# Graph convolutions around cross-attention and GEGLU transformer layers on batched graphs

A Trainium2 kernel in Tile, and a series of changes to it. Each change is traced through the code, then its result is given.

The kernel counts edges into eight dense blocks `C` with one-hot matmuls over 128 edge tiles, and recounts them in `count_any` under `tc.If(unsorted > 0)` when an edge falls outside its window. It then runs L layers of cross-attention and GEGLU on `hall`, and a second aggregation writes `out`. Most large products use seven half-size multiplications, with sums formed on VectorE, GpSimd and in PSUM. Large operands rotate through 36 `slot` buffers, half-size tiles through ten `t512` buffers and matmul outputs through eight `bank` buffers, while `graph` holds the counting tiles until `graph.close()`. Tile places the semaphores from the tile accesses and hands out slots at first writes, in code order within each tag.

## The inputs

The reference program's inputs, by name, type and shape:

~~~text
x: float32 [1024, 512]
src: int32 [16384]
dst: int32 [16384]
L0_gnn_cond: float32 [16, 256, 512]
L0_gnn_bn_w: float32 [512]
L0_gnn_bn_b: float32 [512]
L0_gnn_gcn_in_w: float32 [512, 512]
L0_gnn_gcn_in_b: float32 [512]
L0_gnn_gcn_out_w: float32 [512, 512]
L0_gnn_gcn_out_b: float32 [512]
L0_gnn_Wq: float32 [4, 512, 512]
L0_gnn_Wk: float32 [4, 512, 512]
L0_gnn_Wv: float32 [4, 512, 512]
L0_gnn_Wo: float32 [4, 512, 512]
L0_gnn_ln2_w: float32 [4, 512]
L0_gnn_ln2_b: float32 [4, 512]
L0_gnn_ln3_w: float32 [4, 512]
L0_gnn_ln3_b: float32 [4, 512]
L0_gnn_geglu_w: float32 [4, 512, 4096]
L0_gnn_geglu_b: float32 [4, 4096]
L0_gnn_ffo_w: float32 [4, 2048, 512]
L0_gnn_ffo_b: float32 [4, 512]
~~~

## The kernel

This version passes the check below.

~~~python
from contextlib import ExitStack
import concourse.bass as bass
import concourse.tile as tile
from concourse import mybir
from concourse.masks import make_identity
from concourse._compat import with_exitstack
F32 = mybir.dt.float32
F16 = mybir.dt.float16
BF16 = mybir.dt.bfloat16
I32 = mybir.dt.int32
AF = mybir.ActivationFunctionType
OP = mybir.AluOpType
AX = mybir.AxisListType
P = 128
EPS = 1e-5
RSQRT_SEED = float(0x5F3759DF)
@with_exitstack
def gnn_kernel(
    ctx: ExitStack,
    tc: tile.TileContext,
    x: bass.AP,
    src: bass.AP,
    dst: bass.AP,
    cond: bass.AP,
    bn_w: bass.AP,
    bn_b: bass.AP,
    gcn_in_w: bass.AP,
    gcn_in_b: bass.AP,
    gcn_out_w: bass.AP,
    gcn_out_b: bass.AP,
    Wq: bass.AP,
    Wk: bass.AP,
    Wv: bass.AP,
    Wo: bass.AP,
    ln2_w: bass.AP,
    ln2_b: bass.AP,
    ln3_w: bass.AP,
    ln3_b: bass.AP,
    geglu_w: bass.AP,
    geglu_b: bass.AP,
    ffo_w: bass.AP,
    ffo_b: bass.AP,
    out: bass.AP,
):
    nc = tc.nc
    N, D = x.shape
    E = src.shape[0]
    BS, M, DC = cond.shape
    L = Wq.shape[0]
    DFF = ffo_w.shape[1]
    H = 8
    DH = D // H
    NB = N // P
    KC = D // P
    HP = H // 2
    ET = E // P
    NPG = N // BS
    NG = NB
    R = DFF // D
    MB = M // P
    assert (D, DC, DH, NPG) == (512, 512, 64, 64) and M == 256
    const = ctx.enter_context(tc.tile_pool(name="const", bufs=1))
    slots = ctx.enter_context(tc.tile_pool(name="slots", bufs=36))
    work = ctx.enter_context(tc.tile_pool(name="work", bufs=10))
    hpool = ctx.enter_context(tc.tile_pool(name="hpool", bufs=1))
    rows = ctx.enter_context(tc.tile_pool(name="rows", bufs=2))
    small = ctx.enter_context(tc.tile_pool(name="small", bufs=4))
    dram = ctx.enter_context(tc.tile_pool(name="dram", bufs=1, space=bass.MemoryType.DRAM))
    psum = ctx.enter_context(tc.tile_pool(name="psum", bufs=8, space=bass.MemoryType.PSUM))
    def bank(name):
        return psum.tile([P, 512], F32, tag="bank", name=name)
    def t512(name, dtype=F32):
        return work.tile([P, 512], dtype, tag="t512", name=name)
    def slot(name):
        return slots.tile([P, 2, 512], F32, tag="slot", name=name)
    def slots_of(n, name):
        return [slot(f"{name}_{i}") for i in range(n)]
    def load_w(w2d, name):
        w = slots_of(2, name)
        for i in range(2):
            nc.sync.dma_start(
                w[i], w2d[2 * i * P:2 * (i + 1) * P, :].rearrange("(k p) f -> p k f", p=P)
            )
        return w
    def load_row(vec, offset, name):
        t = rows.tile([P, D], F32, tag="row", name=name)
        nc.sync.dma_start(
            t, bass.AP(tensor=vec.tensor, offset=vec.offset + offset, ap=[[0, P], [1, D]])
        )
        return t
    def four(t):
        return t.rearrange("p (a b) -> p a b", a=4)
    def rsqrt(var, name, eps=0.0):
        k = var.shape[1]
        def t(n, dtype=F32):
            return small.tile([P, k], dtype, tag=f"rs_{n}{k}", name=f"{n}_{name}",
                              bufs=4 if k == 1 else 2)
        v = t("v")
        nc.vector.tensor_scalar(v, var, float(eps), None, OP.add)
        half = t("half", I32)
        nc.vector.tensor_scalar(half, v.bitcast(I32), 1, None, OP.logical_shift_right)
        y = t("y")
        nc.vector.tensor_scalar(y.bitcast(I32), half, -1.0, RSQRT_SEED, OP.mult, OP.add)
        for i in range(3):
            a = t("a")
            nc.vector.scalar_tensor_tensor(a, y, -0.5, v, OP.mult, OP.mult)
            b = t("b")
            nc.vector.tensor_tensor(b, a, y, OP.mult)
            y2 = t("y")
            nc.vector.scalar_tensor_tensor(y2, b, 1.5, y, OP.add, OP.mult)
            y = y2
        return y
    def moments(xts, name):
        n = len(xts)
        mv = small.tile([P, 2 * n], F32, tag=f"mv{n}", name=f"mv_{name}", bufs=2)
        for i, xt in enumerate(xts):
            st = small.tile([P, 6], F32, tag="st", name=f"st_{name}_{i}")
            nc.vector.bn_stats(st, xt)
            nc.vector.bn_aggr(mv[:, 2 * i:2 * i + 2], st)
        return mv, rsqrt(mv.rearrange("p (n c) -> p n c", c=2)[:, :, 1], name, EPS)
    def scaled(xts, mv, rstd, name):
        xns = []
        for i, xt in enumerate(xts):
            xn = t512(f"xn_{name}_{i}")
            nc.vector.tensor_scalar(xn, xt, mv[:, 2 * i:2 * i + 1], rstd[:, i:i + 1],
                                    OP.subtract, OP.mult)
            xns.append(xn)
        return xns
    def normalised(xts, name):
        return scaled(xts, *moments(xts, name), name)
    def transposed(t, name):
        pt = bank(f"tr_{name}")
        for k in range(4):
            nc.tensor.transpose(pt[:, k * P:(k + 1) * P], t[:, k * P:(k + 1) * P], ident)
        return pt
    ident = const.tile([P, P], F32, name="ident")
    make_identity(nc, ident)
    ones = const.tile([P, 1], F32, name="ones")
    nc.vector.memset(ones, 1.0)
    cols = const.tile([P, 4 * L * KC + 2 * KC], F32, name="cols")
    gcols = const.tile([P, L * 2 * DFF // P], F32, name="gcols")
    dinv = const.tile([P, NB], F32, name="dinv")
    c_dram = dram.tile([NB, P, N], F32, name="c_dram")
    LN2W, LN2B, LN3W, LN3B = (i * L * KC for i in range(4))
    BNW = 4 * L * KC
    BNB = BNW + KC
    hall = hpool.tile([P, NB, D], F32, name="hall")
    h = [hall[:, nb, :] for nb in range(NB)]
    cond_dram = dram.tile([NG, P, 7 * 512], F32, name="cond_dram")
    def sums_of_b(t, b11, b12, b21, b22, t1, t2, t4, t_last=None):
        t.tensor_tensor(t1, b12, b11, OP.subtract)
        t.tensor_tensor(b12, b22, b12, OP.subtract)
        t.tensor_tensor(t2, b22, t1, OP.subtract)
        (t_last or t).tensor_tensor(t4, b21, t2, OP.subtract)
    def sums_of_a(t, a11, a12, a21, a22, s1, s2, s4):
        t.tensor_tensor(s1, a21, a22, OP.add)
        t.tensor_tensor(a21, a11, a21, OP.subtract)
        t.tensor_tensor(s2, s1, a11, OP.subtract)
        t.tensor_tensor(s4, a12, s2, OP.subtract)
    def halves_of(t):
        return t.rearrange("p (a b) -> p a b", a=2)
    def cond_blocks(t):
        b = [halves_of(t[i][:, j, :]) for i in range(4) for j in range(2)]
        return [b[0], b[1], b[3], b[6], b[4], b[5], b[2]]
    def prepare_cond(g):
        t = slots_of(4, f"ct_0_{g}")
        tiles = raw_conds.pop(g)
        for i, ctile in enumerate(tiles):
            pt = transposed(ctile, f"cond_{g}_{i}")
            r0 = (i % MB) * P
            to = t[i // MB].rearrange("p a (b c) -> p a b c", b=2)[:, :, :, r0:r0 + P]
            of = pt.rearrange("p (a b c) -> p a b c", a=2, b=2)
            if i % 2:
                nc.vector.tensor_copy(to, of)
            else:
                nc.scalar.copy(to, of)
        b = [t[i][:, j, :] for i in range(4) for j in range(2)]
        sums_of_b(nc.gpsimd, b[0], b[2], b[1], b[3], b[4], b[5], b[6])
        unsaved.append((g, t))
        return cond_blocks(t)
    unsaved, raw_conds = [], {}
    def fetch_cond(g):
        if g < NG:
            raw_conds[g] = [t512(f"cond_{g}_{i}") for i in range(2 * MB)]
            for i, ctile in enumerate(raw_conds[g]):
                nc.sync.dma_start(
                    ctile, cond[2 * g + i // MB, (i % MB) * P:(i % MB + 1) * P, :]
                )
    def save_conds():
        while unsaved:
            g, t = unsaved.pop()
            for i in range(4):
                to = cond_dram[g][:, 1024 * i:min(1024 * (i + 1), 3584)]
                nc.sync.dma_start(to, t[i].rearrange("p a b -> p (a b)")[:, :to.shape[1]])
    def load_cond(l, g):
        t = slots_of(4, f"ct_{l}_{g}")
        for i in range(4):
            of = cond_dram[g][:, 1024 * i:min(1024 * (i + 1), 3584)]
            nc.sync.dma_start(t[i].rearrange("p a b -> p (a b)")[:, :of.shape[1]], of)
        return cond_blocks(t)
    def next_cond(l, g):
        if g < NG:
            conds[l, g] = load_cond(l, g) if l else prepare_cond(g)
    conds = {}
    def blocks_of_w(w):
        return [w[k][:, :, d * M:(d + 1) * M] for d in range(2) for k in range(2)]
    def multiply(to, left, right, cols_of, start):
        for n, (l0, l1, r0, r1) in enumerate(cols_of):
            at = to if len(cols_of) == 1 else to[:, n * (r1 - r0):(n + 1) * (r1 - r0)]
            for k in range(2):
                nc.tensor.matmul(at, left[:, k, l0:l1], right[:, k, r0:r1],
                                 start=start and n == 0 and k == 0,
                                 stop=n == len(cols_of) - 1 and k == 1, skip_group_check=True)
    def blocks_out(t):
        return [t[d][:, :, b * M:(b + 1) * M] for d in range(2) for b in range(2)]
    def of_k(w, right):
        return lambda i, to, start: multiply(
            to, w[i], right[i], [(c * P, (c + 1) * P, 0, M) for c in range(2)], start)
    def of_v(w, right):
        return lambda i, to, start: multiply(
            to, right[i], w[i], [(c * P, (c + 1) * P, 0, M) for c in range(2)], start)
    def begin_kv(l, g, wk, wv):
        right = conds[l, g]
        kT, v = slots_of(2, f"kT_{l}_{g}"), slots_of(2, f"v_{l}_{g}")
        firsts = slot(f"s1_{l}_{g}")
        s1 = [firsts[:, i, :] for i in range(2)]
        a = [bank(f"pa_{x}_{l}_{g}") for x in "kv"]
        of = [of_k(blocks_of_w(wk), right), of_v(blocks_of_w(wv), right)]
        for i in range(2):
            of[i](0, a[i], True)
            nc.scalar.copy(s1[i], a[i])
        for i in range(2):
            of[i](1, a[i], False)
            nc.scalar.copy(blocks_out((kT, v)[i])[0], halves_of(a[i]))
        return kT, v, s1
    graph = ExitStack()
    gp = graph.enter_context(tc.tile_pool(name="graph", bufs=1))
    edges_i = gp.tile([ET, 2, P], I32, name="edges_i")
    nc.sync.dma_start(edges_i[:, 0, :], src.rearrange("(t p) -> t p", p=P))
    nc.scalar.dma_start(edges_i[:, 1, :], dst.rearrange("(t p) -> t p", p=P))
    xs = slots_of(NB // 2, "x")
    xb = [xs[nb // 2][:, nb % 2, :] for nb in range(NB)]
    for nb in range(NB):
        (nc.scalar if nb % 2 else nc.sync).dma_start(xb[nb], x[nb * P:(nb + 1) * P, :])
    w_in = load_w(gcn_in_w, "w_in")
    ids_f = slot("ids_f").rearrange("p a b -> p (a b)")
    nc.gpsimd.iota(ids_f, pattern=[[1, N]], base=0, channel_multiplier=0,
                   allow_small_or_imprecise_dtypes=True)
    ids = gp.tile([P, N], F16, name="ids")
    tid = gp.tile([P, 1], I32, name="tid")
    nc.gpsimd.iota(tid, pattern=[[0, 1]], base=0, channel_multiplier=1)
    n_cols = cols.shape[1]
    prow = gp.tile([n_cols, P], F32, name="prow")
    at = 0
    for vec in (ln2_w, ln2_b, ln3_w, ln3_b):
        nc.gpsimd.dma_start(prow[at:at + L * KC, :], vec.rearrange("l (k p) -> (l k) p", p=P))
        at += L * KC
    for vec in (bn_w, bn_b):
        nc.gpsimd.dma_start(prow[at:at + KC, :], vec.rearrange("(k p) -> k p", p=P))
        at += KC
    grow = gp.tile([P, P], F32, name="grow")
    nc.gpsimd.dma_start(grow, geglu_b.rearrange("l (c p) -> (l c) p", p=P))
    WIN = 48
    AHEAD = (WIN - N // ET) // 2
    first_of = [min(max(t * (N // ET) - AHEAD, 0), N - WIN) for t in range(ET)]
    edges_f = gp.tile([ET, 3, P], F32, name="edges_f")
    nc.vector.tensor_copy(edges_f[:, 2, :], edges_i[:, 1, :])
    first = gp.tile([P, 2], F32, name="first")
    nc.vector.tensor_scalar(first[:, 0:1], tid, float(N // ET), float(-AHEAD), OP.mult, OP.add)
    nc.vector.tensor_scalar(first[:, 0:1], first[:, 0:1], 0.0, float(N - WIN), OP.max, OP.min)
    nc.vector.tensor_scalar(first[:, 1:2], first[:, 0:1], float(WIN), None, OP.add)
    part_i = gp.tile([ET, 2, P], I32, name="part_i")
    nc.vector.tensor_scalar(part_i[:, 0, :], edges_i[:, 0, :], P - 1, None, OP.bitwise_and)
    nc.vector.tensor_scalar(part_i[:, 1, :], edges_i[:, 0, :], 7, None, OP.logical_shift_right)
    high = gp.tile([ET, P], F32, name="high")
    nc.vector.tensor_copy(high, part_i[:, 1, :])
    nc.vector.tensor_copy(edges_f[:, 0, :], part_i[:, 0, :])
    nc.vector.scalar_tensor_tensor(edges_f[:, 1, :], high, float(WIN), edges_f[:, 2, :],
                                   OP.mult, OP.add)
    nc.vector.tensor_scalar(edges_f[:, 1, :], edges_f[:, 1, :], first[:, 0:1], None, OP.subtract)
    ends = gp.tile([P, 2], F32, name="ends")
    nc.vector.tensor_reduce(ends[:, 0:1], edges_f[:, 2, :], AX.X, OP.min)
    nc.vector.tensor_reduce(ends[:, 1:2], edges_f[:, 2, :], AX.X, OP.max)
    outside = gp.tile([P, 2], F32, name="outside")
    nc.vector.tensor_tensor(outside[:, 0:1], ends[:, 0:1], first[:, 0:1], OP.is_lt)
    nc.vector.tensor_tensor(outside[:, 1:2], ends[:, 1:2], first[:, 1:2], OP.is_ge)
    pe = bank("edges")
    for i in range(2):
        nc.tensor.transpose(pe[:, i * P:(i + 1) * P], edges_f[:, i, :], ident)
    pout = bank("outside")
    nc.tensor.matmul(pout[:1, :2], ones, outside, start=True, stop=True)
    pc = bank("pc")
    nc.tensor.transpose(pc[:, :n_cols], prow, ident[:n_cols, :n_cols])
    pg = bank("pg")
    nc.tensor.transpose(pg[:, :P], grow, ident)
    edges_t = gp.tile([P, 2, ET], F32, name="edges_t")
    nc.scalar.copy(edges_t, pe[:, :2 * P].rearrange("p (a b) -> p a b", a=2))
    low_t, key_t = edges_t[:, 0, :], edges_t[:, 1, :]
    minus_low = gp.tile([P, ET], F32, name="minus_low")
    nc.scalar.mul(minus_low, pe[:, :P], -1.0)
    n_out = gp.tile([1, 2], F32, name="n_out")
    nc.vector.tensor_copy(n_out, pout[:1, :2])
    total_out = gp.tile([1, 1], I32, name="total_out")
    nc.vector.tensor_tensor(total_out, n_out[:, 0:1], n_out[:, 1:2], OP.add)
    nc.scalar.copy(cols, pc[:, :n_cols])
    nc.scalar.copy(gcols, pg[:, :P])
    nc.scalar.copy(ids, ids_f)
    unsorted = nc.values_load(total_out, min_val=0, max_val=2 * P)
    h0T = [slots_of(2, f"h0T{i}") for i in range(2)]
    for i in range(2):
        blocks = range(4 * i, 4 * i + 4)
        for nb, xn in zip(blocks, normalised([xb[nb] for nb in blocks], f"x{i}")):
            pt = transposed(xn, f"x{nb}")
            c0 = (nb % 4) * P
            for k in range(2):
                nc.scalar.activation(h0T[i][k][:, :, c0:c0 + P], four(pt)[:, 2 * k:2 * k + 2, :],
                                     AF.Relu)
    bmv = small.tile([P, KC, 2], F32, tag="bmv", name="bmv", bufs=1)
    bst = small.tile([P, KC, 2, 6], F32, tag="bst", name="bst", bufs=1)
    for i in range(2):
        for k in range(KC):
            nc.vector.bn_stats(bst[:, k, i, :], h0T[i][k // 2][:, k % 2, :])
    for k in range(KC):
        nc.vector.bn_aggr(bmv[:, k, :], bst[:, k, :, :].rearrange("p a b -> p (a b)"))
    bvar = small.tile([P, KC], F32, tag="bvar", name="bvar", bufs=1)
    nc.vector.tensor_copy(bvar, bmv[:, :, 1])
    brs = rsqrt(bvar, "bn", EPS)
    bscale, bmean, bshift = (small.tile([P, KC], F32, tag=f"{n}", name=f"{n}", bufs=1)
                             for n in ("bscale", "bmean", "bshift"))
    nc.vector.tensor_tensor(bscale, brs, cols[:, BNW:BNW + KC], OP.mult)
    nc.vector.tensor_tensor(bmean, bmv[:, :, 0], bscale, OP.mult)
    nc.vector.tensor_tensor(bshift, cols[:, BNB:BNB + KC], bmean, OP.subtract)
    for i in range(2):
        for k in range(KC):
            hk = h0T[i][k // 2][:, k % 2, :]
            if k % 2:
                nc.vector.tensor_scalar(hk, hk, bscale[:, k:k + 1], bshift[:, k:k + 1],
                                        OP.mult, OP.add)
            else:
                nc.scalar.activation(hk, hk, AF.Identity, bias=bshift[:, k:k + 1],
                                     scale=bscale[:, k:k + 1])
    def project_steps(nb, hT, w, name, hs, scale=None):
        ph = bank(f"hw_{name}_{nb}")
        c0 = (nb % 4) * P
        for k in range(KC):
            nc.tensor.matmul(ph, hT[nb // 4][k // 2][:, k % 2, c0:c0 + P],
                             w[k // 2][:, k % 2, :], start=(k == 0), stop=(k == KC - 1),
                             skip_group_check=True)
            yield
        if scale is None:
            nc.scalar.copy(hs[nb], ph)
        else:
            nc.vector.tensor_scalar(hs[nb], ph, scale[:, nb:nb + 1], None, OP.mult)
    def project_block(*args):
        for _ in project_steps(*args):
            pass
    def rows_of(name):
        pairs = slots_of(NB // 2, name)
        return [pairs[nb // 2][:, nb % 2, :] for nb in range(NB)]
    C = slots_of(NB, "c")
    by_source = [c.rearrange("p a (s n) -> p (a s) n", n=P) for c in C]
    sums_t = slot("sums_t").rearrange("p a b -> p (a b)")
    def degrees(d):
        nc.vector.tensor_reduce(sums_t[:, d * P:(d + 1) * P],
                                by_source[d].rearrange("p s n -> p n s"), AX.X, OP.add)
    def low_hot(t, name):
        hot = gp.tile([P, P], BF16, tag="low", name=name, bufs=6)
        nc.vector.tensor_scalar(hot, ids[:, :P], low_t[:, t:t + 1], None, OP.is_equal)
        return hot
    def low_hots(t, n):
        off = gp.tile([P, n, P], BF16, tag="off", name=f"off_{t}", bufs=2)
        for i in range(n):
            nc.scalar.activation(off[:, i, :], ids[:, :P], AF.Abs, bias=minus_low[:, t + i:t + i + 1])
        nc.scalar.activation(off, off, AF.Relu, bias=1.0, scale=-1.0)
        return [off[:, i, :] for i in range(n)]
    HALF = P // 2
    acc, counted, lows = {}, {}, {}
    def touched(t):
        f = first_of[t]
        return range(f // HALF, (f + WIN - 1) // HALF + 1)
    def count(t):
        if t % 8 == 0:
            lows.update(zip(range(t + 4, t + 8), low_hots(t + 4, 4)))
        low = lows.pop(t) if t in lows else low_hot(t, f"lo_{t}")
        hot = gp.tile([P, NB, WIN], BF16, tag="hot", name=f"hot_{t}", bufs=10)
        nc.vector.tensor_scalar(hot.rearrange("p s n -> p (s n)"), ids[:, :NB * WIN],
                                key_t[:, t:t + 1], None, OP.is_equal)
        for j in touched(t):
            begun = j in acc
            if not begun:
                acc[j] = bank(f"cs_{j}")
            done = t + 1 == ET or j not in touched(t + 1)
            n0, n1 = max(first_of[t], j * HALF), min(first_of[t] + WIN, (j + 1) * HALF)
            to = acc[j].rearrange("p (s n) -> p s n", n=HALF)
            nc.tensor.matmul(to[:, :, n0 - j * HALF:n1 - j * HALF],
                             low, hot[:, :, n0 - first_of[t]:n1 - first_of[t]],
                             start=not begun, stop=done, skip_group_check=True)
            if done:
                nc.scalar.copy(by_source[j // 2][:, :, j % 2 * HALF:(j % 2 + 1) * HALF], to)
                if j % 2:
                    counted[j // 2] = t
        for d, when in list(counted.items()):
            if t - when >= 8:
                degrees(d)
                del counted[d]
    def count_any():
        pe = bank("edges_any")
        for i, of in enumerate((edges_f[:, 2, :], high)):
            nc.tensor.transpose(pe[:, i * P:(i + 1) * P], of, ident)
        both = slot("both")[:, :, :ET]
        nc.vector.tensor_copy(both, pe[:, :2 * P].rearrange("p (a b) -> p a b", a=2))
        masks = slot("masks").rearrange("p a (s t) -> p (a s) t", t=ET)
        for s in range(NB):
            nc.vector.tensor_scalar(masks[:, s, :], both[:, 1, :], float(s), None, OP.is_equal)
        for quarter in range(4):
            of = [bank(f"ca_{quarter}_{s}") for s in range(4)]
            n0 = quarter * 2 * P
            for t in range(ET):
                low = low_hot(t, f"la_{quarter}_{t}")
                for s in range(NB):
                    hot = gp.tile([P, 2 * P], BF16, tag="hot", name=f"ha_{quarter}_{t}_{s}",
                                  bufs=10)
                    nc.vector.tensor_scalar(hot, ids[:, n0:n0 + 2 * P], both[:, 0, t:t + 1],
                                            masks[:, s, t:t + 1], OP.is_equal, OP.mult)
                    c0 = s % 2 * 2 * P
                    nc.tensor.matmul(of[s // 2][:, c0:c0 + 2 * P], low, hot,
                                     start=(t == 0 and s % 2 == 0),
                                     stop=(t == ET - 1 and s % 2 == 1), skip_group_check=True)
            for s in range(4):
                for i in range(2):
                    for q in range(2):
                        nc.scalar.copy(by_source[2 * quarter + q][:, 2 * s + i, :],
                                       of[s][:, (2 * i + q) * P:(2 * i + q + 1) * P])
        for d in range(NB):
            degrees(d)
    raw_wk, raw_wv = load_w(Wk[0], "wk_0"), load_w(Wv[0], "wv_0")
    fetch_cond(0)
    fetch_cond(1)
    hs_in = rows_of("hs_in")
    steps = (step for nb in range(NB) for step in project_steps(nb, h0T, w_in, "in", hs_in))
    for t in range(ET):
        if t % (ET // (NB * KC)) == 0:
            next(steps)
        count(t)
        if t == ET // 2:
            next_cond(0, 0)
    for _ in steps:
        pass
    begun = begin_kv(0, 0, raw_wk, raw_wv)
    for d in counted:
        degrees(d)
    with tc.If(unsorted > 0):
        count_any()
    pdeg = bank("deg")
    for d in range(NB):
        nc.tensor.matmul(pdeg[:, d:d + 1], sums_t[:, d * P:(d + 1) * P], ones,
                         start=True, stop=True, skip_group_check=True)
    deg = small.tile([P, NB], F32, tag="deg", name="deg", bufs=1)
    nc.vector.tensor_scalar(deg, pdeg[:, :NB], 1.0, None, OP.add)
    nc.vector.tensor_copy(dinv, rsqrt(deg, "deg"))
    for d in range(NB):
        nc.sync.dma_start(c_dram[d], C[d].rearrange("p a b -> p (a b)"))
    next_cond(0, 1)
    def aggregate(hs, name, emit):
        for d in range(NB):
            pa = bank(f"agg_{name}_{d}")
            for s in range(NB):
                nc.tensor.matmul(pa, by_source[d][:, s, :], hs[s],
                                 start=(s == 0), stop=(s == NB - 1))
            emit(d, pa, hs[d])
    bias_in = load_row(gcn_in_b, 0, "bias_in")
    def into_h(d, pa, own):
        nc.vector.tensor_tensor(h[d], pa, own, OP.add)
        nc.vector.scalar_tensor_tensor(h[d], h[d], dinv[:, d:d + 1], bias_in, OP.mult, OP.add)
    for nb in range(NB):
        own = hs_in[nb]
        if nb % 2:
            nc.vector.tensor_scalar(own, own, dinv[:, nb:nb + 1], None, OP.mult)
        else:
            nc.scalar.mul(own, own, dinv[:, nb:nb + 1])
    def acc_tile(name):
        return accs.tile([P, 512], F32, tag="acc", name=name)
    def norm(blocks, name):
        return dict(zip(blocks, normalised([h[nb] for nb in blocks], name)))
    def turn(xn, to_halves, c0, wcol, bcol, name, by=(0, 1)):
        pt = transposed(xn, name)
        for k in range(KC):
            to = to_halves[k // 2][:, k % 2, c0:c0 + P]
            of = pt[:, k * P:(k + 1) * P]
            w, b = cols[:, wcol + k:wcol + k + 1], cols[:, bcol + k:bcol + k + 1]
            if by[k % 2]:
                nc.vector.tensor_scalar(to, of, w, b, OP.mult, OP.add)
            else:
                nc.scalar.activation(to, of, AF.Identity, bias=b, scale=w)
    def weight_sums(w, name):
        s = slots_of(2, name)
        blk = blocks_of_w(w)
        s1, s2, s4 = (halves_of(s[i // 2][:, i % 2, :]) for i in range(3))
        sums_of_a(nc.gpsimd, *blk, s1, s2, s4)
        return [blk[0], blk[1], s4, blk[3], s1, s2, blk[2]]
    def seven(name, product, c11, c12, c21, c22, s1=None):
        b, c, d = (bank(f"{n}_{name}") for n in ("pb", "pc", "pd"))
        begun = s1 is not None
        if not begun:
            a = bank(f"pa_{name}")
            product(0, a, True)
            s1 = acc_tile(f"s1_{name}")
            nc.scalar.copy(s1, a)
        product(5, b, True)
        u2 = acc_tile(f"u2_{name}")
        nc.vector.tensor_tensor(u2, b, s1, OP.add)
        product(6, c, True)
        u3 = acc_tile(f"u3_{name}")
        nc.vector.tensor_tensor(u3, c, u2, OP.add)
        product(4, d, True)
        nc.vector.tensor_tensor(c22, halves_of(d), halves_of(u3), OP.add)
        if not begun:
            product(1, a, False)
            nc.scalar.copy(c11, halves_of(a))
        product(3, c, False)
        nc.vector.tensor_tensor(c21, halves_of(c), halves_of(u2), OP.add)
        product(2, d, False)
        nc.vector.tensor_tensor(c12, halves_of(d), halves_of(u2), OP.add)
    def kv(l, g, wk, wv, between=lambda: None, begun=None):
        right = conds.pop((l, g))
        if begun is None:
            kT, v, s1 = slots_of(2, f"kT_{l}_{g}"), slots_of(2, f"v_{l}_{g}"), (None, None)
        else:
            kT, v, s1 = begun
        k11, k12, k21, k22 = blocks_out(kT)
        v11, v21, v12, v22 = blocks_out(v)
        seven(f"k_{l}_{g}", of_k(wk, right), k11, k12, k21, k22, s1[0])
        between()
        seven(f"v_{l}_{g}", of_v(wv, right), v11, v12, v21, v22, s1[1])
        return kT, v
    def scores(l, g, qT, kT):
        c0 = (g % 4) * P
        probs = []
        banks = [bank(f"sc_{l}_{g}_{u}") for u in range(4)]
        for c2 in range(2):
            for a in range(2):
                for j in range(2):
                    pj = slice(j * DH, (j + 1) * DH)
                    for b in range(2):
                        nc.tensor.matmul(
                            banks[2 * c2 + j][b * NPG:(b + 1) * NPG, a * M:(a + 1) * M],
                            qT[g // 4][c2][pj, a, c0 + b * NPG:c0 + (b + 1) * NPG],
                            kT[c2][pj, a, b * M:(b + 1) * M], start=True, stop=True)
        for u in range(4):
            ps3 = banks[u].rearrange("p (a m) -> p a m", a=2)
            nmax = small.tile([P, 2], F32, tag="nmax", name=f"nmax_{l}_{g}_{u}")
            nc.vector.tensor_reduce(nmax, ps3, AX.X, OP.max, negate=True)
            pr = t512(f"pr_{l}_{g}_{u}")
            pr3 = pr.rearrange("p (a m) -> p a m", a=2)
            tot = small.tile([P, 2], F32, tag="tot", name=f"tot_{l}_{g}_{u}")
            for a in range(2):
                nc.scalar.activation(pr3[:, a, :], ps3[:, a, :], AF.Exp,
                                     bias=nmax[:, a:a + 1], accum_out=tot[:, a:a + 1])
            inv = small.tile([P, 2], F32, tag="inv", name=f"inv_{l}_{g}_{u}")
            nc.vector.reciprocal(inv, tot)
            for a in range(2):
                nc.vector.tensor_scalar(pr3[:, a, :], pr3[:, a, :], inv[:, a:a + 1], None, OP.mult)
            probs.append(pr)
        return probs
    def mix(l, g, probs, v, between=lambda: None):
        oT = t512(f"oT_{l}_{g}")
        po = bank(f"po_{l}_{g}")
        def weigh(c2, pTs):
            for a in range(2):
                c = 2 * c2 + a
                for b in range(2):
                    for m in range(MB):
                        for j in range(2):
                            n0 = c * P + b * NPG
                            at = (a * MB + m) * P + b * NPG
                            nc.tensor.matmul(
                                po[j * DH:(j + 1) * DH, n0:n0 + NPG],
                                v[b][:, m, c * P + j * DH:c * P + (j + 1) * DH],
                                pTs[j][:, at:at + NPG],
                                start=(m == 0), stop=(m == MB - 1))
        last = None
        for c2 in range(2):
            pTs = []
            for j in range(2):
                u = 2 * c2 + j
                pt = transposed(probs[u], f"pr_{l}_{g}_{u}")
                pT = t512(f"pT_{l}_{g}_{u}")
                if j:
                    nc.vector.tensor_copy(pT, pt)
                else:
                    nc.scalar.copy(pT, pt)
                pTs.append(pT)
            if last is not None:
                between()
                weigh(*last)
            last = (c2, pTs)
        weigh(*last)
        nc.vector.tensor_copy(oT, po)
        return oT
    def attn_out(l, g, oT, wo):
        pw = bank(f"pw_{l}_{g}")
        for c in range(HP):
            nc.tensor.matmul(pw, oT[:, c * P:(c + 1) * P], wo[c // 2][:, c % 2, :],
                             start=(c == 0), stop=(c == HP - 1))
        nc.vector.tensor_tensor(h[g], pw, h[g], OP.add)
    def order7(blk, s1, s2, s4):
        return [blk[0], blk[1], s4, blk[3], s1, s2, blk[2]]
    def load_geglu(l, r):
        return [load_w(geglu_w[l][:, r * D:(r + 1) * D], f"wval_{l}_{r}"),
                load_w(geglu_w[l][:, DFF + r * D:DFF + (r + 1) * D], f"wgate_{l}_{r}")]
    def load_out(l, r):
        return load_w(ffo_w[l][r * D:(r + 1) * D, :], f"wff_{l}_{r}")
    def geglu_weights(l, r, wval, wgate):
        s = slots_of(3, f"ges_{l}_{r}")
        sums_of_a(nc.gpsimd, *wval, *wgate, *s)
        return order7([*wval, *wgate], *s)
    def out_weights(t, l, r, wff):
        s = slots_of(2, f"wffs_{l}_{r}")
        b11, b12, b21, b22 = (wff[k][:, :, d * M:(d + 1) * M] for k in range(2) for d in range(2))
        t1, t2, t4 = (halves_of(s[i // 2][:, i % 2, :]) for i in range(3))
        sums_of_b(t, b11, b12, b21, b22, t1, t2, t4)
        return [b11, b21, b22, t4, t1, t2, b12]
    class Quad:
        def __init__(self, l, r, c, left, right, fT):
            self.n, self.c, self.fT = f"{l}_{r}_{c}", c, fT
            self.cv = l * 2 * DFF // P + r * KC + c
            self.left, self.right = left, right
        def product(self, i, to, start):
            multiply(to, self.left[i], self.right[i],
                     [(self.c * P, (self.c + 1) * P, 0, 512)], start)
        def first(self):
            self.a = bank(f"ga_{self.n}")
            self.product(0, self.a, True)
            self.s1 = acc_tile(f"gs1_{self.n}")
            nc.scalar.copy(self.s1, self.a)
        def second(self):
            self.product(1, self.a, False)
        def gate(self, pre, name):
            cg = self.cv + DFF // P
            nc.scalar.activation(pre, pre, AF.Gelu, bias=gcols[:, cg:cg + 1])
        def rest(self):
            n, c, bias = self.n, self.c, gcols[:, self.cv:self.cv + 1]
            pb, pc, pd = (bank(f"{x}_{n}") for x in ("gb", "gc", "gd"))
            self.product(5, pb, True)
            u2 = acc_tile(f"gu2_{n}")
            nc.vector.tensor_tensor(u2, pb, self.s1, OP.add)
            self.product(6, pc, True)
            u3 = acc_tile(f"gu3_{n}")
            nc.vector.tensor_tensor(u3, pc, u2, OP.add)
            self.product(4, pd, True)
            g1 = t512(f"g1_{n}")
            nc.vector.tensor_tensor(g1, pd, u3, OP.add)
            self.gate(g1, n)
            self.product(3, pc, False)
            g0 = t512(f"g0_{n}")
            nc.vector.tensor_tensor(g0, pc, u2, OP.add)
            self.gate(g0, n)
            self.product(2, pd, False)
            v1 = acc_tile(f"gv1_{n}")
            nc.vector.scalar_tensor_tensor(v1, pd, bias, u2, OP.add, OP.add)
            f0, f1 = (self.fT[i][c // 2][:, c % 2, :] for i in range(2))
            nc.vector.tensor_tensor(f1, v1, g1, OP.mult)
            return lambda: nc.vector.scalar_tensor_tensor(f0, self.a, bias, g0, OP.add, OP.mult)
    def quads_of(l, r, left, right):
        fT = [slots_of(2, f"fT_{l}_{r}_{i}") for i in range(2)]
        return fT, slots_of(3, f"fs_{l}_{r}"), [Quad(l, r, c, left, right, fT) for c in range(KC)]
    def geglu(quads, fT, s, begun, beside=lambda c: None):
        for c, q in enumerate(quads):
            if not begun:
                q.first()
            last = q.rest()
            if not begun:
                q.second()
            last()
            k = c % 2
            beside(c)
            a11, a12, a21, a22 = (fT[i][j][:, k, :] for i in range(2) for j in range(2))
            s1, s2, s4 = (x[:, k, :] for x in s)
            if c < 2:
                nc.vector.tensor_tensor(a21, a11, a21, OP.subtract)
            else:
                nc.vector.tensor_tensor(s2, a22, a21, OP.subtract)
                nc.vector.tensor_tensor(s1, s2, a11, OP.add)
                nc.vector.tensor_tensor(s4, a12, s2, OP.subtract)
        return order7([*fT[0], *fT[1]], *s)
    def ffn_out(l, r, s, left, right, last):
        n = f"{l}_{r}_{s}"
        t = nc.vector if last else nc.gpsimd
        a, b, c, d = (bank(f"{x}_{n}") for x in ("fa", "fb", "fc", "fd"))
        h11, h12, h21, h22 = (hall[:, 4 * i + 2 * s:4 * i + 2 * s + 2, j * M:(j + 1) * M]
                              for i in range(2) for j in range(2))
        def product(i, to, start):
            multiply(to, left[i], right[i],
                     [((2 * s + q) * P, (2 * s + q + 1) * P, 0, M) for q in range(2)], start)
        product(0, a, True)
        s1 = acc_tile(f"fs1_{n}")
        nc.scalar.copy(s1, a)
        product(6, c, True)
        s7 = acc_tile(f"fs7_{n}")
        nc.scalar.copy(s7, c)
        product(4, d, True)
        nc.vector.tensor_tensor(h22, halves_of(d), h22, OP.add)
        product(5, b, True)
        u2 = acc_tile(f"fu2_{n}")
        nc.vector.tensor_tensor(u2, b, s1, OP.add)
        t.tensor_tensor(h21, halves_of(u2), h21, OP.add)
        t.tensor_tensor(h12, halves_of(u2), h12, OP.add)
        t.tensor_tensor(s7, s7, u2, OP.add)
        t.tensor_tensor(h22, halves_of(s7), h22, OP.add)
        product(1, a, False)
        nc.vector.tensor_tensor(h11, halves_of(a), h11, OP.add)
        product(3, c, False)
        nc.vector.tensor_tensor(h21, halves_of(c), h21, OP.add)
        product(2, d, False)
        nc.vector.tensor_tensor(h12, halves_of(d), h12, OP.add)
    xns = {}
    def into_h_and_norm(d, pa, own):
        into_h(d, pa, own)
        xns.update(norm([d], f"ln2_0_{d}"))
        if d >= 2:
            turn_first(0, [d - 2])
    def ready_first(l, blocks):
        for i in range(0, len(blocks), 2):
            pair = blocks[i:i + 2]
            xns.update({nb: h[nb] for nb in pair} if l == L else norm(pair, f"ln2_{l}_{pair[0]}"))
    def turn_first(l, blocks):
        for nb in blocks:
            xn, c0 = xns.pop(nb), nb % 4 * P
            if l < L:
                turn(xn, lnT[nb // 4], c0, LN2W + l * KC, LN2B + l * KC, f"ln2_{l}_{nb}")
            else:
                pt = transposed(xn, f"hT_{nb}")
                for k in range(2):
                    nc.scalar.copy(lnT[nb // 4][k][:, :, c0:c0 + P],
                                   four(pt)[:, 2 * k:2 * k + 2, :])
    lnT = [slots_of(2, f"ln2T_0_{i}") for i in range(2)]
    aggregate(hs_in, "in", into_h_and_norm)
    graph.close()
    accs = ctx.enter_context(tc.tile_pool(name="accs", bufs=6))
    def load_rest(l):
        return (load_w(Wq[l], f"wq_{l}"), load_w(Wo[l], f"wo_{l}"),
                load_row(ffo_b, l * D, f"ffb_{l}"))
    def load_projections(l):
        wk, wv = load_w(Wk[l], f"wk_{l}"), load_w(Wv[l], f"wv_{l}")
        wk, wv = weight_sums(wk, f"wks_{l}"), weight_sums(wv, f"wvs_{l}")
        next_cond(l, 0)
        return (wk, wv, *load_rest(l))
    def load_last():
        w = load_w(gcn_out_w, "w_out")
        bias = load_row(gcn_out_b, 0, "bias_out")
        again = slots_of(NB, "ce")
        for d in range(NB):
            by_source[d] = again[d].rearrange("p a (s n) -> p (a s) n", n=P)
            nc.sync.dma_start(again[d].rearrange("p a b -> p (a b)"), c_dram[d])
        return w, bias
    projections = (weight_sums(raw_wk, "wks_0"), weight_sums(raw_wv, "wvs_0"), *load_rest(0))
    left_to_turn = [NB - 2, NB - 1]
    for l in range(L):
        wk, wv, wq, wo, ffb = projections
        kv_next = kv(l, 0, wk, wv, lambda: ready_first(l, left_to_turn[2:]) if l else None, begun)
        begun = None
        turn_first(l, left_to_turn)
        if l:
            next_cond(l, 1)
        qT = []
        for i in range(2):
            qt = slots_of(2, f"qT_{l}_{i}")
            for c in range(HP):
                pq = bank(f"pq_{l}_{i}_{c}")
                for k in range(KC):
                    nc.tensor.matmul(pq, wq[k // 2][:, k % 2, c * P:(c + 1) * P],
                                     lnT[i][k // 2][:, k % 2, :],
                                     start=(k == 0), stop=(k == KC - 1))
                nc.scalar.mul(qt[c // 2][:, c % 2, :], pq, DH ** -0.5)
            qT.append(qt)
        ln3T = [slots_of(2, f"ln3T_{l}_{i}") for i in range(2)]
        ln3S = slots_of(3, f"ln3S_{l}")
        right = [ln3T[0][0], ln3T[0][1], ln3T[1][1], ln3S[2], ln3S[0], ln3S[1], ln3T[1][0]]
        def ln3_norm(nb):
            ln3_scale(nb, moments([h[nb]], f"ln3_{l}_{nb}"))
        def ln3_scale(nb, of):
            xns[nb], = scaled([h[nb]], *of, f"ln3_{l}_{nb}")
            nc.gpsimd.tensor_tensor(h[nb], h[nb], ffb, OP.add)
        def ln3_turn(nb, by=(0, 1)):
            turn(xns.pop(nb), ln3T[nb // 4], nb % 4 * P, LN3W + l * KC, LN3B + l * KC,
                 f"ln3_{l}_{nb}", by)
        def ln3_sums(t, nb):
            c0 = nb % 4 * P
            of = [ln3T[i][k][:, :, c0:c0 + P] for k in range(2) for i in range(2)]
            sums_of_b(t, *of, *(x[:, :, c0:c0 + P] for x in ln3S), nc.gpsimd)
        oT = None
        for g in range(NG - 1):
            kT, v = kv_next
            if g == NG - 2:
                raw = load_geglu(l, 0)
            if l == 0:
                fetch_cond(g + 2)
            probs = scores(l, g, qT, kT)
            if g == NG - 2:
                left = geglu_weights(l, 0, *raw)
            if g:
                attn_out(l, g - 1, oT, wo)
                of = moments([h[g - 1]], f"ln3_{l}_{g - 1}")
                kv_next = kv(l, g + 1, wk, wv, lambda: ln3_scale(g - 1, of))
            else:
                kv_next = kv(l, g + 1, wk, wv)
            save_conds()
            next_cond(l, g + 2)
            if g:
                ln3_turn(g - 1)
                if g - 1 >= 4:
                    ln3_sums(nc.gpsimd, g - 1)
            oT = mix(l, g, probs, v)
        g = NG - 1
        kT, v = kv_next
        fT, fS, quads = quads_of(l, 0, left, right)
        probs = scores(l, g, qT, kT)
        attn_out(l, g - 1, oT, wo)
        quads[0].first()
        quads[1].first()
        oT = mix(l, g, probs, v, quads[2].first)
        ln3_norm(g - 1)
        attn_out(l, g, oT, wo)
        ln3_norm(g)
        quads[3].first()
        quads[0].second()
        ln3_turn(g - 1, (0, 0))
        ln3_sums(nc.vector, g - 1)
        for q in quads[1:]:
            q.second()
        ln3_turn(g, (1, 1))
        ln3_sums(nc.vector, g)
        last = l == L - 1
        lnT = None
        base, fetched = [], {}
        def fetch_x(nb):
            fetched[nb] = t512(f"x_again_{nb}")
            nc.sync.dma_start(fetched[nb], x[nb * P:(nb + 1) * P, :])
        def base_of(nb):
            if nb + 1 < NB:
                fetch_x(nb + 1)
            xt = fetched.pop(nb)
            xn, = normalised([xt], f"again_{nb}")
            nc.vector.scalar_tensor_tensor(base[nb], xn, 0.0, xt, OP.max, OP.add)
        for r in range(R):
            if r:
                wff = out_weights(nc.gpsimd, l, r, raw_out)
            else:
                raw_out = load_out(l, 0)
            if r + 1 < R:
                raw = load_geglu(l, r + 1)
            if r:
                fT, fS, quads = quads_of(l, r, left, right)
                beside = lambda c: None
                if last and r >= R - 2:
                    beside = lambda c: base_of(4 * (r - R + 2) + c)
            else:
                if last:
                    base.extend(rows_of("base"))
                    fetch_x(0)
                wff = []
                beside = lambda c: wff.extend(
                    out_weights(nc.vector, l, 0, raw_out) if c == 2 else [])
            fT = geglu(quads, fT, fS, not r, beside)
            if r + 1 < R:
                raw_out = load_out(l, r + 1)
                left = geglu_weights(l, r + 1, *raw)
                for s in range(2):
                    ffn_out(l, r, s, fT, wff, False)
            else:
                lnT = [slots_of(2, f"ln2T_{l + 1}_{i}") for i in range(2)]
                if last:
                    w_out, bias_out = load_last()
                else:
                    projections = load_projections(l + 1)
                ffn_out(l, r, 0, fT, wff, True)
                ready_first(l + 1, [0, 1, 4, 5])
                ffn_out(l, r, 1, fT, wff, True)
                turn_first(l + 1, [0, 1, 4, 5])
                left_to_turn = [2, 3, 6, 7]
                ready_first(l + 1, left_to_turn[:2])
    ready_first(L, left_to_turn[2:])
    turn_first(L, left_to_turn)
    def into_out(d, pa, own):
        nc.gpsimd.tensor_tensor(base[d], base[d], bias_out, OP.add)
        ot = t512(f"ot_{d}")
        nc.vector.tensor_tensor(ot, pa, own, OP.add)
        nc.vector.scalar_tensor_tensor(ot, ot, dinv[:, d:d + 1], base[d], OP.mult, OP.add)
        nc.sync.dma_start(out[d * P:(d + 1) * P, :], ot)
    hs_out = rows_of("hs_out")
    for nb in range(NB):
        project_block(nb, lnT, w_out, "out", hs_out, dinv)
    aggregate(hs_out, "out", into_out)
_INS = [
    "x", "src", "dst", "L0_gnn_cond", "L0_gnn_bn_w", "L0_gnn_bn_b",
    "L0_gnn_gcn_in_w", "L0_gnn_gcn_in_b", "L0_gnn_gcn_out_w", "L0_gnn_gcn_out_b",
    "L0_gnn_Wq", "L0_gnn_Wk", "L0_gnn_Wv", "L0_gnn_Wo",
    "L0_gnn_ln2_w", "L0_gnn_ln2_b", "L0_gnn_ln3_w", "L0_gnn_ln3_b",
    "L0_gnn_geglu_w", "L0_gnn_geglu_b", "L0_gnn_ffo_w", "L0_gnn_ffo_b",
]
def kernel(**inputs):
    import numpy as _np
    import concourse.bacc as _bacc
    import concourse.tile as _tile
    from concourse import mybir as _mybir
    from concourse.bass_utils import run_bass_kernel_spmd as _run
    nc = _bacc.Bacc("TRN2", target_bir_lowering=False, num_devices=1)
    arrays, args = {}, []
    for name in _INS:
        a = _np.ascontiguousarray(inputs[name])
        arrays[f"in_{name}_dram"] = a
        args.append(
            nc.dram_tensor(
                f"in_{name}_dram", a.shape, _mybir.dt.from_np(a.dtype), kind="ExternalInput"
            ).ap()
        )
    shape = tuple(inputs["x"].shape)
    args.append(
        nc.dram_tensor("out_0_dram", shape, _mybir.dt.float32, kind="ExternalOutput").ap()
    )
    with _tile.TileContext(nc) as tc:
        gnn_kernel(tc, *args)
    r = _run(nc, [arrays], core_ids=[0])
    return r.results[0]["out_0_dram"]
~~~

## The check

Each version is built for the chip and then run in the instruction-level simulator with its race detector on. The run must end, and the outputs must be finite and agree with the reference within bounds. A version can fail by a data race (a PSUM bank conflict among them), a semaphore race, a deadlock, NaN or inf, wrong values, a read of memory that it has not written, or a refusal by the build. The simulator fills memory that was never written with NaN and refuses most reads of bytes that still belong to an earlier tile. Tile gives a tile its slot at its first write; tiles of one tag take their slots in the order in which the code first writes them, while other ready work may be reordered; a deadlock over slots is found when the kernel is built.

## Change 1, to the kernel above

~~~diff
--- before.py
+++ after.py
@@ -360,11 +360,14 @@
     C = slots_of(NB, "c")
     by_source = [c.rearrange("p a (s n) -> p (a s) n", n=P) for c in C]
     sums_t = slot("sums_t").rearrange("p a b -> p (a b)")
+    pdeg = bank("deg")
     def degrees(d):
         nc.vector.tensor_reduce(sums_t[:, d * P:(d + 1) * P],
                                 by_source[d].rearrange("p s n -> p n s"), AX.X, OP.add)
+        nc.tensor.matmul(pdeg[:, d:d + 1], sums_t[:, d * P:(d + 1) * P], ones,
+                         start=True, stop=True, skip_group_check=True)
     def low_hot(t, name):
-        hot = gp.tile([P, P], BF16, tag="low", name=name, bufs=6)
+        hot = gp.tile([P, P], BF16, tag="low", name=name, bufs=10)
         nc.vector.tensor_scalar(hot, ids[:, :P], low_t[:, t:t + 1], None, OP.is_equal)
         return hot
     def low_hots(t, n):
@@ -451,10 +454,6 @@
         degrees(d)
     with tc.If(unsorted > 0):
         count_any()
-    pdeg = bank("deg")
-    for d in range(NB):
-        nc.tensor.matmul(pdeg[:, d:d + 1], sums_t[:, d * P:(d + 1) * P], ones,
-                         start=True, stop=True, skip_group_check=True)
     deg = small.tile([P, NB], F32, tag="deg", name="deg", bufs=1)
     nc.vector.tensor_scalar(deg, pdeg[:, :NB], 1.0, None, OP.add)
     nc.vector.tensor_copy(dinv, rsqrt(deg, "deg"))
~~~

The degree matmuls into `pdeg` move from after `count_any` into `degrees`, with `bank("deg")` requested earlier, and the `low` tag goes from six buffers to ten. Two things are to be checked: whether the `graph` pool with ten `low` buffers fits in SBUF beside the other open pools, and whether `pdeg` holds the final column sums on both paths around `tc.If(unsorted > 0)`.

`graph` is opened while `const`, `slots`, `work`, `hpool`, `rows` and `small` are open. The Trainium skill's page "SBUF — State Buffer" leaves about 208 KiB of each partition usable. `slots` takes 36 × 4096 B, `work` 10 × 2048 B, `hall` 16384 B and `rows` 2 × 2048 B, together 184 KiB, which leaves 24576 B. With each tile padded to 32 B, `small` takes 2688 B, 1600 B of it in the `rs_` tags, and `const` at least 1184 B. So `graph` has at most 20704 B.

In `graph` the nine single-buffer arrays from `edges_i` to `minus_low` need 8704 B, six tiny tiles 192 B, `off` 2 × 1024 B and `hot` 10 × 768 B, together 18624 B. `low` with `bufs=10` adds 10 × 256 B. The total of 21184 B exceeds the space, so the pool cannot be placed.

`pdeg` is sound: `degrees(d)` overwrites column `d` under `start=True`, the calls inside `count_any` stand after the earlier ones, and `deg` reads behind the block.

Verdict: the build refuses it.

Result: the version was refused by the build.

~~~text
ValueError: Not enough space for pool "graph" with 20.6875 kb per partition, max_allocated=0 in MemoryType.SB. There was 19.875 kb per partition left
  Pool allocated at kernel.py:237
  line 921, in kernel: gnn_kernel(tc, *args)
~~~

## Change 2, to the kernel above

~~~diff
--- before.py
+++ after.py
@@ -417,15 +417,15 @@
             n0 = quarter * 2 * P
             for t in range(ET):
                 low = low_hot(t, f"la_{quarter}_{t}")
-                for s in range(NB):
-                    hot = gp.tile([P, 2 * P], BF16, tag="hot", name=f"ha_{quarter}_{t}_{s}",
-                                  bufs=10)
-                    nc.vector.tensor_scalar(hot, ids[:, n0:n0 + 2 * P], both[:, 0, t:t + 1],
-                                            masks[:, s, t:t + 1], OP.is_equal, OP.mult)
-                    c0 = s % 2 * 2 * P
-                    nc.tensor.matmul(of[s // 2][:, c0:c0 + 2 * P], low, hot,
-                                     start=(t == 0 and s % 2 == 0),
-                                     stop=(t == ET - 1 and s % 2 == 1), skip_group_check=True)
+                for s in range(4):
+                    hot = t512(f"ha_{quarter}_{t}_{s}", BF16).rearrange("p (a n) -> p a n", a=2)
+                    for i in range(2):
+                        nc.vector.tensor_scalar(hot[:, i, :], ids[:, n0:n0 + 2 * P],
+                                                both[:, 0, t:t + 1],
+                                                masks[:, 2 * s + i, t:t + 1],
+                                                OP.is_equal, OP.mult)
+                    nc.tensor.matmul(of[s], low, hot.rearrange("p a n -> p (a n)"),
+                                     start=(t == 0), stop=(t == ET - 1))
             for s in range(4):
                 for i in range(2):
                     for q in range(2):
~~~

In `count_any`, pairs of 256-column `hot` tiles become one 512-column BF16 tile from the `t512` tag, and one matmul per `of[s]` replaces two. Two things are to be checked: whether the `ha_` tiles obtain `t512` slots inside the `tc.If` while `raw_conds` still holds group 1, and whether the halves of `hot` match the columns that the copies into `by_source` read.

`fetch_cond(0)` and `fetch_cond(1)` each fill four `t512` tiles. Group 0's are read by `prepare_cond(0)` at `t == ET // 2`; group 1's are read only in `next_cond(0, 1)`, behind the `tc.If`. Four of ten buffers are therefore held at the block and six are free. The body writes 4 × 128 × 4 = 2048 `ha_` tiles in this tag. These are more tiles than buffers, so the body uses all ten. The block is scheduled as one unit, so those ten must be free before it starts.

The `cond_1_` tiles are freed by transposes into `tr_cond_1_` banks. In the `bank` tag these stand behind `edges_any`, whose first write is inside the block. The block waits for `t512` buffers, these wait for the transposes, and the transposes wait for the block. `aggregate`, which reads `bias_in`, stays stuck behind it.

The halves themselves match: mask `2 * s + i` fills columns from `i * 256`, and the copy for that source block reads `(2 * i + q) * P`.

Verdict: it deadlocks.

Result: the version deadlocked.

~~~text
DeadlockException: Deadlock detected!
Tile ffb_1_14497 (needed by I-14498, InstDMACopy from kernel.py::87) is waiting for a slot of tag 'row' of pool 'rows' (bufs=2); all of that tag's slots are held by bias_in_10662, ffb_0_11082.
Tile ha_0_0_0_1288 (needed by I-1267, BassTileConditionalBlock from kernel.py::452) is waiting for a slot of tag 't512' of pool 'work' (bufs=10); only 4 of that tag's slots are held (by cond_1_0_410, cond_1_1_411, cond_1_2_412, cond_1_3_413), but this control-flow block can't start until as many are free as its body uses.
If the tiles on a line above must be live at the same time, raise bufs= for their tag or give some of them another tag.
  line 921, in kernel: with _tile.TileContext(nc) as tc:
~~~

## Change 3, to the kernel above

~~~diff
--- before.py
+++ after.py
@@ -778,9 +778,12 @@
         right = [ln3T[0][0], ln3T[0][1], ln3T[1][1], ln3S[2], ln3S[0], ln3S[1], ln3T[1][0]]
         def ln3_norm(nb):
             ln3_scale(nb, moments([h[nb]], f"ln3_{l}_{nb}"))
-        def ln3_scale(nb, of):
+        def ln3_bias(nb, t=nc.gpsimd):
+            t.tensor_tensor(h[nb], h[nb], ffb, OP.add)
+        def ln3_scale(nb, of, biased=True):
             xns[nb], = scaled([h[nb]], *of, f"ln3_{l}_{nb}")
-            nc.gpsimd.tensor_tensor(h[nb], h[nb], ffb, OP.add)
+            if biased:
+                ln3_bias(nb)
         def ln3_turn(nb, by=(0, 1)):
             turn(xns.pop(nb), ln3T[nb // 4], nb % 4 * P, LN3W + l * KC, LN3B + l * KC,
                  f"ln3_{l}_{nb}", by)
@@ -796,10 +799,12 @@
             if l == 0:
                 fetch_cond(g + 2)
             probs = scores(l, g, qT, kT)
-            if g == NG - 2:
-                left = geglu_weights(l, 0, *raw)
             if g:
                 attn_out(l, g - 1, oT, wo)
+            if g == NG - 2:
+                kv_next = kv(l, g + 1, wk, wv, lambda: ln3_norm(g - 1))
+                left = geglu_weights(l, 0, *raw)
+            elif g:
                 of = moments([h[g - 1]], f"ln3_{l}_{g - 1}")
                 kv_next = kv(l, g + 1, wk, wv, lambda: ln3_scale(g - 1, of))
             else:
~~~

At `g == NG - 2`, `geglu_weights` moves after `attn_out` and the last group's `kv`, and `ln3_norm` runs whole between `kv`'s two halves; the bias addition becomes `ln3_bias`. Two things are to be checked: whether the `slot` tag's 36 buffers suffice with `kT` and `v` first written before `ges`, and whether `moments` reads `h[g - 1]` after `attn_out`'s addition and before `ffb`'s.

At `g == NG - 2` the `slot` tag holds `wk` and `wv` with their sums (8), `wo` (2), `qT` (4), `ln3T` (4), `ln3S` (3), the current `kT` and `v` (4), the last group's `ct_` tiles (4) and `raw` (4), which is 33. The new `kT` makes 35. The old `kT` was last read in `scores`, which stands earlier, and the four slots of `wk` end with the first `seven`. The new `v` therefore finds room: 35 − 2 − 4 + 2 = 31. `ges` then takes three, 34 at most, even before `wv` and the `ct_` tiles are freed. No release waits for `ges`, and `left` is first used in `quads_of` after the loop. The 36 buffers suffice.

`attn_out(l, g - 1, oT, wo)` writes `h[g - 1]` on VectorE before `kv` is called. `between()` then runs `ln3_norm(g - 1)`: `bn_stats` reads `h[g - 1]`, `scaled` reads it again, and `ln3_bias` adds `ffb` on GpSimd last. Tile orders these accesses to `hall` as written. Both reads therefore see the right `h`, and `xns[g - 1]` is set before `ln3_turn(g - 1)` pops it.

Verdict: it passes the check.

Result: the version passed the check.

## Change 4, to the kernel above

~~~diff
--- before.py
+++ after.py
@@ -360,9 +360,12 @@
     C = slots_of(NB, "c")
     by_source = [c.rearrange("p a (s n) -> p (a s) n", n=P) for c in C]
     sums_t = slot("sums_t").rearrange("p a b -> p (a b)")
+    pdeg = bank("deg")
     def degrees(d):
         nc.vector.tensor_reduce(sums_t[:, d * P:(d + 1) * P],
                                 by_source[d].rearrange("p s n -> p n s"), AX.X, OP.add)
+        nc.tensor.matmul(pdeg[:, d:d + 1], sums_t[:, d * P:(d + 1) * P], ones,
+                         start=True, stop=True, skip_group_check=True)
     def low_hot(t, name):
         hot = gp.tile([P, P], BF16, tag="low", name=name, bufs=6)
         nc.vector.tensor_scalar(hot, ids[:, :P], low_t[:, t:t + 1], None, OP.is_equal)
@@ -451,10 +454,6 @@
         degrees(d)
     with tc.If(unsorted > 0):
         count_any()
-    pdeg = bank("deg")
-    for d in range(NB):
-        nc.tensor.matmul(pdeg[:, d:d + 1], sums_t[:, d * P:(d + 1) * P], ones,
-                         start=True, stop=True, skip_group_check=True)
     deg = small.tile([P, NB], F32, tag="deg", name="deg", bufs=1)
     nc.vector.tensor_scalar(deg, pdeg[:, :NB], 1.0, None, OP.add)
     nc.vector.tensor_copy(dinv, rsqrt(deg, "deg"))
~~~

The matmuls that sum the degrees into `pdeg` move into `degrees`, and `bank("deg")` is requested before the counting loop instead of after `count_any`. Two things are to be checked: whether eight `bank` buffers suffice with `pdeg` held from the first `degrees` call until `deg` is computed, and whether the columns of `pdeg` are final when `deg` reads them, with `tc.If(unsorted > 0)` taken or not.

`pdeg` takes its bank at the first `degrees` call, at t = 26, eight trips after block 0 is counted at t = 18. In the loop a 48-column window touches at most two 64-column halves, so two `acc` banks are live beside one `ph`, one `tr_cond_0_` bank and `pdeg`: five of eight. `begin_kv` needs two. Inside the block, `both` must read `edges_any` before any `hot` exists, so that bank ends before the four `of` banks begin; with `pdeg`, itself written in this body, a quarter holds five. Every other bank is freed by its own copies, and none of those made before the block waits for it or for `deg`, so the other seven banks can be free when it starts.

Without the branch, blocks 0 to 6 pass `t - when >= 8` within the loop and block 7, counted at t = 127, is left to `for d in counted:`. All eight columns are written. With the branch, `count_any` refills `by_source` and calls `degrees` for all eight, and each matmul overwrites its column under `start=True`. That flag clears written-bits across the bank and leaves the other columns' data. `deg` reads behind the block, so its columns are final on both paths.

Verdict: it passes the check.

Result: the version passed the check.

## Change 5, to the kernel above

~~~diff
--- before.py
+++ after.py
@@ -417,15 +417,15 @@
             n0 = quarter * 2 * P
             for t in range(ET):
                 low = low_hot(t, f"la_{quarter}_{t}")
-                for s in range(NB):
-                    hot = gp.tile([P, 2 * P], BF16, tag="hot", name=f"ha_{quarter}_{t}_{s}",
-                                  bufs=10)
-                    nc.vector.tensor_scalar(hot, ids[:, n0:n0 + 2 * P], both[:, 0, t:t + 1],
-                                            masks[:, s, t:t + 1], OP.is_equal, OP.mult)
-                    c0 = s % 2 * 2 * P
-                    nc.tensor.matmul(of[s // 2][:, c0:c0 + 2 * P], low, hot,
-                                     start=(t == 0 and s % 2 == 0),
-                                     stop=(t == ET - 1 and s % 2 == 1), skip_group_check=True)
+                for s in range(4):
+                    hot = t512(f"ha_{quarter}_{t}_{s}", BF16).rearrange("p (a n) -> p a n", a=2)
+                    for i in range(2):
+                        nc.vector.tensor_scalar(hot[:, i, :], ids[:, n0:n0 + 2 * P],
+                                                both[:, 0, t:t + 1],
+                                                masks[:, 2 * s + i, t:t + 1],
+                                                OP.is_equal, OP.mult)
+                    nc.tensor.matmul(of[s], low, hot.rearrange("p a n -> p (a n)"),
+                                     start=(t == 0), stop=(t == ET - 1))
             for s in range(4):
                 for i in range(2):
                     for q in range(2):
@@ -446,7 +446,6 @@
             next_cond(0, 0)
     for _ in steps:
         pass
-    begun = begin_kv(0, 0, raw_wk, raw_wv)
     for d in counted:
         degrees(d)
     with tc.If(unsorted > 0):
@@ -460,6 +459,7 @@
     nc.vector.tensor_copy(dinv, rsqrt(deg, "deg"))
     for d in range(NB):
         nc.sync.dma_start(c_dram[d], C[d].rearrange("p a b -> p (a b)"))
+    begun = begin_kv(0, 0, raw_wk, raw_wv)
     next_cond(0, 1)
     def aggregate(hs, name, emit):
         for d in range(NB):
~~~

`count_any` builds 512-column `hot` tiles from the `t512` tag with one matmul per `of[s]`, and `begin_kv` moves from before the `tc.If` to after the `c_dram` stores. Two things are to be checked: whether the `ha_` tiles obtain `t512` slots while `raw_conds` holds group 1, and whether `firsts`, `kT` and `v` obtain `slot` buffers in their new place, before `next_cond(0, 1)`.

The `t512` tag has ten buffers. Group 0's four `cond_` tiles are finished by `prepare_cond(0)` in the counting loop. Group 1's four wait for `prepare_cond(1)`, which `next_cond(0, 1)` calls behind the `tc.If`. `begin_kv` reads `conds`, which are `slot` tiles, so its move frees nothing here and six buffers are free. The block's 2048 `ha_` tiles are more than the ten buffers, so they run through all ten. As an `If` body is one scheduling unit, all ten must be free at its start.

Group 1 is released by transposes into `tr_cond_1_` banks, which follow `edges_any` in the `bank` tag, and `edges_any` is first written inside the block. The block therefore waits for buffers whose readers wait for the block. `into_h`, the reader of `bias_in`, is never reached.

The second place holds: `C` 8, raw weights 4, `hs_in` 4, `ct_0_0` 4 and `sums_t` 1 make 21. `kT`, `v` and `firsts` make 26, and `ct_0_1` makes 30 of 36.

Verdict: it deadlocks.

Result: the version deadlocked.

~~~text
DeadlockException: Deadlock detected!
Tile ffb_1_14497 (needed by I-14498, InstDMACopy from kernel.py::87) is waiting for a slot of tag 'row' of pool 'rows' (bufs=2); all of that tag's slots are held by bias_in_10662, ffb_0_11082.
Tile ha_0_0_0_1261 (needed by I-1240, BassTileConditionalBlock from kernel.py::451) is waiting for a slot of tag 't512' of pool 'work' (bufs=10); only 4 of that tag's slots are held (by cond_1_0_410, cond_1_1_411, cond_1_2_412, cond_1_3_413), but this control-flow block can't start until as many are free as its body uses.
If the tiles on a line above must be live at the same time, raise bufs= for their tag or give some of them another tag.
  line 921, in kernel: with _tile.TileContext(nc) as tc:
~~~

## Change 6, on top of change 4

~~~diff
--- before.py
+++ after.py
@@ -420,15 +420,15 @@
             n0 = quarter * 2 * P
             for t in range(ET):
                 low = low_hot(t, f"la_{quarter}_{t}")
-                for s in range(NB):
-                    hot = gp.tile([P, 2 * P], BF16, tag="hot", name=f"ha_{quarter}_{t}_{s}",
-                                  bufs=10)
-                    nc.vector.tensor_scalar(hot, ids[:, n0:n0 + 2 * P], both[:, 0, t:t + 1],
-                                            masks[:, s, t:t + 1], OP.is_equal, OP.mult)
-                    c0 = s % 2 * 2 * P
-                    nc.tensor.matmul(of[s // 2][:, c0:c0 + 2 * P], low, hot,
-                                     start=(t == 0 and s % 2 == 0),
-                                     stop=(t == ET - 1 and s % 2 == 1), skip_group_check=True)
+                for s in range(4):
+                    hot = t512(f"ha_{quarter}_{t}_{s}", BF16).rearrange("p (a n) -> p a n", a=2)
+                    for i in range(2):
+                        nc.vector.tensor_scalar(hot[:, i, :], ids[:, n0:n0 + 2 * P],
+                                                both[:, 0, t:t + 1],
+                                                masks[:, 2 * s + i, t:t + 1],
+                                                OP.is_equal, OP.mult)
+                    nc.tensor.matmul(of[s], low, hot.rearrange("p a n -> p (a n)"),
+                                     start=(t == 0), stop=(t == ET - 1))
             for s in range(4):
                 for i in range(2):
                     for q in range(2):
~~~

`count_any` now builds each `hot` as a 512-column BF16 tile from the `t512` tag and issues one matmul per `of[s]`, while `degrees` still writes `pdeg`. Two things are to be checked: whether the `ha_` tiles obtain `t512` slots inside the `tc.If` while `raw_conds` holds group 1, and whether `edges_any` and the four `of` banks fit beside the held `pdeg`.

Four `t512` tiles of group 1 are loaded by `fetch_cond(1)` before the counting loop, and their only readers are the transposes of `prepare_cond(1)`, after the `tc.If`. Group 0's four have been read at `t == ET // 2`. Six of ten buffers are free when the block is due. Its body now writes 2048 `ha_` tiles there, more than the ten buffers, so the body uses all ten. The body cannot interleave with outside instructions, and the block can't start until as many buffers are free as its body uses, so it cannot start with six.

The circle closes through `bank`: `tr_cond_1_0` stands behind `edges_any` and the `ca_` banks in that tag, and those are first written inside the block. The block needs the `cond_1_` buffers, their transposes need a bank after `edges_any`, and `edges_any` needs the block. `bias_in`, read in `aggregate` behind it, is never released.

The banks would suffice: `edges_any` is read into `both` before the first `of` write, so a quarter holds four `of` banks and `pdeg`, five of eight.

Verdict: it deadlocks.

Result: the version deadlocked.

~~~text
DeadlockException: Deadlock detected!
Tile ffb_1_14505 (needed by I-14506, InstDMACopy from kernel.py::87) is waiting for a slot of tag 'row' of pool 'rows' (bufs=2); all of that tag's slots are held by bias_in_10670, ffb_0_11090.
Tile ha_0_0_0_1297 (needed by I-1276, BassTileConditionalBlock from kernel.py::455) is waiting for a slot of tag 't512' of pool 'work' (bufs=10); only 4 of that tag's slots are held (by cond_1_0_411, cond_1_1_412, cond_1_2_413, cond_1_3_414), but this control-flow block can't start until as many are free as its body uses.
If the tiles on a line above must be live at the same time, raise bufs= for their tag or give some of them another tag.
  line 920, in kernel: with _tile.TileContext(nc) as tc:
~~~
